# Eight gated residual stages of attention, low-rank adapters and feed-forward networks

A Trainium2 kernel in raw Bass, and a series of changes to it. Each change is traced through the code, then its result is given.

The activations `m.X`, eight blocks of 128 by 256, stay in SBUF while eight stages add gated updates to them. Each stage normalises the blocks in two groups of four: the vector engine takes moments, GpSimd forms `rstd`, and `norm.scale` writes the normalised blocks to `m.xn`, `m.xn_all` or work tiles and counts them in `norm.xn`. In most stages the PE transposes them and multiplies into PSUM banks, with operands split into high and low parts where `split_matmul` is used. The vector engine adds the gated result to `m.X` and counts blocks in `m.x_done`. Semaphores order the engines against each other: shared counters run on from stage to stage, and `m.step` with `m.wait_steps` orders dependent vector instructions.

## The inputs

The reference program's inputs, by name, type and shape:

~~~text
x: float32 [8, 128, 256]
ctx_2048: float32 [8, 128, 256]
mask_BxS2_bk0: bool [8, 128]
g_xattn: float32 [4]
g_ffn: float32 [4]
L0_xattn_Wq: float32 [256, 256]
L0_xattn_Wg: float32 [256, 256]
L0_xattn_bg: float32 [256]
L0_xattn_Wkv: float32 [512, 256]
L0_xattn_Wo: float32 [256, 256]
L0_ffn_Wr: float32 [256, 8]
L0_ffn_br: float32 [8]
L0_ffn_Wd: float32 [8, 256, 16]
L0_ffn_bd: float32 [8, 16]
L0_ffn_Wu: float32 [8, 16, 256]
L0_ffn_bu: float32 [8, 256]
L1_xattn_gamma: float32 []
L1_ffn_shared_w1: float32 [2, 256, 176]
L1_ffn_shared_b1: float32 [2, 176]
L1_ffn_shared_w2: float32 [2, 176, 256]
L1_ffn_shared_b2: float32 [2, 256]
L1_ffn_routed_w1: float32 [16, 256, 176]
L1_ffn_routed_b1: float32 [16, 176]
L1_ffn_routed_w2: float32 [16, 176, 256]
L1_ffn_routed_b2: float32 [16, 256]
L1_ffn_centroids: float32 [16, 256]
L1_ffn_bias: float32 [16]
L2_ffn_gate_w: float32 [704, 256]
L2_ffn_up_w: float32 [704, 256]
L2_ffn_down_w: float32 [256, 704]
L2_ffn_gate_s: float32 [704]
L2_ffn_up_s: float32 [704]
L2_ffn_down_s: float32 [256]
L3_xattn_w: float32 [256]
L3_xattn_u: float32 [256]
L3_ffn_router_w: float32 [8, 256]
L3_ffn_experts_down: float32 [8, 256, 16]
L3_ffn_experts_up: float32 [8, 16, 256]
~~~

## The kernel

This version passes the check below. Parts that the changes do not touch are left out, as marked.

~~~python
from contextlib import ExitStack
import numpy as np
import concourse.bass as bass
from concourse import mybir
ALU = mybir.AluOpType
ACT = mybir.ActivationFunctionType
F32 = mybir.dt.float32
F32R = mybir.dt.float32r
U8 = mybir.dt.uint8
AX_X = mybir.AxisListType.X
P = 128
NB = 8
D = 256
KC = D // P
G = 4
NG = NB // G
BIG = 3.0e38
LN_EPS = 1e-5
STAGES = 8
class Machine:
    def __init__(self, nc, ctx, dram):
        self.nc, self.ctx, self.dram = nc, ctx, dram
# ... lines 23 to 41 left out
        self.bank = [ctx.enter_context(nc.psum_tensor(f"bank{i}", [P, 512], F32)) for i in range(8)]
# ... lines 43 to 60 left out
    def step(self, instruction):
        instruction.then_inc(self.vector_steps, 1)
        self.steps += 1
    def wait_steps(self, dve):
        dve.wait_ge(self.vector_steps, self.steps)
    def sb(self, name, shape, dt=F32):
        return self.ctx.enter_context(self.nc.sbuf_tensor(name, shape, dt))
# ... lines 68 to 77 left out
    def sem(self, name):
        return self.ctx.enter_context(self.nc.semaphore(name))
    def x_at(self, stage, b):
        return NB * stage + b
CONST_COLS = 2 * P + 20
ARENA_F = 19000
ARENA_R = 9216
# ... lines 85 to 91 left out
class Norm:
    def __init__(self, m, stage):
        self.m, self.stage = m, stage
        self.passed = stage * NG
        self.mv, self.veps, self.rstd, self.xn = m.norm_mv, m.norm_veps, m.norm_rstd, m.norm_xn
    def xn_at(self, n):
        return G * self.passed + n
    def vector(self, dve, g, out):
        self.moments(dve, g)
        self.scale(dve, g, out)
    def moments(self, dve, g):
        m = self.m
        for j in range(G):
            if self.stage:
                dve.wait_ge(m.x_done, m.x_at(self.stage - 1, G * g + j + 1))
            else:
                dve.wait_ge(m.x_in[g], 16)
            m.step(dve.bn_stats(m.stats[:, j, :], m.X[:, G * g + j, :]))
        for j in range(G):
            m.wait_steps(dve)
            dve.bn_aggr(m.mv[:, j, :], m.stats[:, j, :]).then_inc(self.mv, 1)
    def scale(self, dve, g, out):
        m = self.m
        dve.wait_ge(self.rstd, self.passed + g + 1)
        for j in range(G):
            b = G * g + j
            dve.tensor_scalar(out(j), m.X[:, b, :], m.mv[:, j, 0:1], m.rstd[:, j:j + 1],
                              ALU.subtract, ALU.mult).then_inc(self.xn, 1)
    def gpsimd(self, pool, g):
        m = self.m
        pool.wait_ge(self.mv, self.xn_at(G * g + G))
        pool.tensor_scalar(m.veps[:, :], m.mv[:, :, 1], LN_EPS, None, ALU.add).then_inc(self.veps, 1)
        pool.wait_ge(self.veps, self.passed + g + 1)
        pool.tensor_tensor(m.rstd[:, :], m.veps[:, :], m.minus_half[:, 0:G], ALU.pow).then_inc(self.rstd, 1)
class Transposed:
# ... lines 127 to 133 left out
    def lo_at(self, groups):
        return KC * (self.passed + groups)
    def tensor(self, pe, g, xn):
        pe.wait_ge(self.norm.xn, self.norm.xn_at(G * g + G))
        for c in range(KC):
            for j in range(G):
                mm = pe.transpose(self.banks[g][c][:, j * P:(j + 1) * P], xn(j)[:, c * P:(c + 1) * P], self.m.ident)
        mm.then_inc(self.raw, 1)
# ... lines 142 to 147 left out
    def vector(self, dve, g):
        for c in range(KC):
            dve.wait_ge(self.hi_ready, KC * (self.passed + g) + c + 1)
            dve.tensor_tensor(self.lo(g, c), self.bank(g, c), f(self.hi(g, c)), ALU.subtract).then_inc(self.lo_ready, 1)
# ... lines 152 to 167 left out
def l0_attention(m, stage):
    HD = 16
# ... lines 170 to 172 left out
    W = m.work([P, KC, 5 * D])
# ... lines 174 to 269 left out
    def vector(dve, next_moments, next_head):
# ... lines 271 to 316 left out
        def outputs(g):
# ... lines 318 to 321 left out
            for j in range(G):
                dve.wait_ge(out_ready, G * g + j + 1)
                dve.scalar_tensor_tensor(m.X[:, G * g + j, :], out_bank(j), half_tg[:, 0:1], m.X[:, G * g + j, :],
                                         ALU.mult, ALU.add).then_inc(m.x_done, 1)
        for c in range(KC):
            dve.wait_ge(ct_hi_ready, c + 1)
            dve.tensor_tensor(ct_lo[:, c, :, :], m.CT[:, c, 0:G, :], f(ct_hi[:, c, :, :]), ALU.subtract).then_inc(ct_ready, 1)
        weights(0)
        norm.vector(dve, 0, lambda j: xn[0][:, j, :])
        weights(1)
        dve.wait_ge(m.tg_ready, 1)
        m.step(dve.tensor_scalar(half_tg[:, :], m.tg[:, 0:1], 0.5, None, ALU.mult))
        keys(0)
        for g in range(NG):
            queries(g)
            if g + 1 < NG:
                norm.vector(dve, g + 1, lambda j: xn[1][:, j, :])
            summaries(g)
            attention(g)
# ... lines 341 to 343 left out
    def tensor(pe):
        def w(name, c, n0=0, n1=None):
            a, b = cols[name]
            a, b = a + n0, b if n1 is None else a + n1
            return W_hi[:, c, a:b], W_lo[:, c, a:b]
        def keys(g):
# ... lines 350 to 358 left out
        def queries(g):
            xt.tensor(pe, g, lambda j: xn[g][:, j, :])
            pe.wait_ge(w_lo_ready, 2)
            pe.wait_ge(xt.lo_ready, xt.lo_at(g + 1))
# ... lines 363 to 371 left out
        def summaries(g):
            for j in range(G):
                pe.wait_ge(k_ready, G * g + (G if j < 2 else j + 1))
                pe.wait_ge(v_ready, G * g + (G if j < 2 else j + 1))
                if j >= 2:
                    pe.wait_ge(summary_ready, G * g + j - 1)
# ... lines 378 to 389 left out
        def outputs(g):
# ... lines 391 to 397 left out
            for j in range(G):
# ... lines 399 to 401 left out
                for c in range(KC):
                    mm = split_matmul(pe, out_bank(j), (gt_hi[:, j, c, :], gt_lo[:, j, c, :]), w("o", c), c == 0, c == KC - 1)
                mm.then_inc(out_ready, 1)
        pe.wait_ge(w_lo_ready, 1)
# ... lines 406 to 415 left out
def adapters(m, stage, name, first):
    E, R, K = 8, 16, 2
    BONUS = 3.0 * (1.0 - 1 / 625)
    ER = E * R
    s = lambda x: m.sem(f"{name}_{x}")
    gate = m.tg[:, 4:5] if first else m.tg[:, 7:8]
    norm = Norm(m, stage)
    xt = Transposed(m, [[m.bank[4], m.bank[5]], [m.bank[6], m.bank[7]]], norm,
                    lambda g, c: m.xt_hi[:, c, G * g:G * g + G, :], lambda g, c: m.xt_lo[:, c, G * g:G * g + G, :])
    W = m.sb(f"{name}_w", [P, KC, ER + E])
    W_hi = m.sb(f"{name}_w_hi", [P, KC, ER + E], F32R)
    W_lo = m.sb(f"{name}_w_lo", [P, KC, ER + E], F32R)
    up = m.sb(f"{name}_up", [P, D])
    if first:
        bias = m.sb(f"{name}_bias", [P, ER + E])
        up_bias = m.sb(f"{name}_up_bias", [E, D])
    per_group = lambda shape: [m.work(shape) for _ in range(NG)]
    xn = [m.xn, m.work([P, G, D])]
    proj = per_group([P, G, ER + E])
    logits = per_group([P, G, 2 * E])
    top = per_group([P, G, 8])
    chosen = per_group([P, G, 8])
    marked = per_group([P, G, 2 * E])
    mask = per_group([P, G, E])
    shifted = per_group([P, G, E])
    expd = per_group([P, G, E])
    kept = per_group([P, G, E])
    total = per_group([P, G])
    inv = per_group([P, G])
    weight = per_group([P, G, E])
    hidden = per_group([P, G, ER])
    hidden_t = per_group([P, G, P])
    weight_t = per_group([E, G, P])
    loaded, w_parts, pads = s("loaded"), s("w_parts"), s("pads")
    projected, proj_ready = s("projected"), s("proj")
    shifted_ready, exp_ready = s("shifted"), s("exp")
    hidden_ready = s("hidden")
    turned, turned_ready, out_ready = s("turned"), s("turned_copy"), s("out")
    proj_bank = lambda j: m.bank[j][:, 0:ER + E]
    turn_bank = lambda j: m.bank[6 + j % 2]
    out_bank = lambda j: m.bank[j][:, 0:D]
    LOADS = 4 if first else 2
    def load(sp):
        sp.dma_start(W[:, :, :], m.dram[f"{name}_w"].rearrange("p (c n) -> p c n", c=KC)).then_inc(loaded, 16)
        sp.dma_start(up[:, :], m.dram[f"{name}_up"]).then_inc(loaded, 16)
        if first:
            sp.dma_start(bias[:, :], m.dram[f"{name}_bias"].broadcast_to((P, ER + E))).then_inc(loaded, 16)
            sp.dma_start(up_bias[:, :], m.dram[f"{name}_up_bias"]).then_inc(loaded, 16)
    def gpsimd(pool):
        pool.wait_ge(loaded, 16 * LOADS)
        pool.tensor_copy(W_hi[:, :, :], W[:, :, :]).then_inc(w_parts, 1)
        pool.wait_ge(w_parts, 1)
        pool.tensor_tensor(W_lo[:, :, :], W[:, :, :], f(W_hi[:, :, :]), ALU.subtract).then_inc(w_parts, 1)
        norm.gpsimd(pool, 0)
        pool.wait_ge(m.x_done, m.x_at(stage, 0))
        for g in range(NG):
            pool.memset(logits[g][:, :, E:2 * E], -BIG).then_inc(pads, 1)
            pool.memset(chosen[g][:, :, :], -BIG).then_inc(pads, 1)
        norm.gpsimd(pool, 1)
    def scalar(act):
        def project(g):
            if not first:
                for j in range(G):
                    act.wait_ge(projected, G * g + j + 1)
                    act.activation(proj[g][:, j, :], proj_bank(j), ACT.Copy).then_inc(proj_ready, 1)
# ... lines 481 to 483 left out
        def turn(g):
            for j in range(G):
                act.wait_ge(turned, G * g + j + 1)
                act.activation(hidden_t[g][:, j, :], turn_bank(j)[:, 0:P], ACT.Copy).then_inc(turned_ready, 1)
                if first:
                    act.activation(weight_t[g][:, j, :], turn_bank(j)[0:E, D:D + P], ACT.Copy).then_inc(turned_ready, 1)
        act.wait_ge(m.x_done, m.x_at(stage, 0))
# ... lines 491 to 498 left out
    def head(dve):
        norm.scale(dve, 0, lambda j: xn[0][:, j, :])
    def vector(dve, next_moments, next_head):
        def project(g):
            if first:
                for j in range(G):
                    dve.wait_ge(projected, G * g + j + 1)
                    dve.tensor_tensor(proj[g][:, j, :], proj_bank(j), bias[:, :], ALU.add).then_inc(proj_ready, 1)
        def route(g):
            dve.wait_ge(proj_ready, G * g + G)
            dve.wait_ge(pads, 2 * NG)
            m.step(dve.tensor_scalar(logits[g][:, :, 0:E], proj[g][:, :, ER:ER + E], BONUS if first else 0.0, None, ALU.add))
            m.wait_steps(dve)
            for j in range(G):
                m.step(dve.max(top[g][:, j, :], logits[g][:, j, :]))
            m.wait_steps(dve)
            m.step(dve.tensor_copy(chosen[g][:, :, 0:K], top[g][:, :, 0:K]))
            dve.tensor_tensor(shifted[g][:, :, :], logits[g][:, :, 0:E], top[g][:, :, 0:1].broadcast_to((P, G, E)), ALU.subtract).then_inc(shifted_ready, 1)
            m.wait_steps(dve)
            for j in range(G):
                m.step(dve.match_replace(marked[g][:, j, :], chosen[g][:, j, :], logits[g][:, j, :], BIG))
            m.wait_steps(dve)
            m.step(dve.tensor_tensor(mask[g][:, :, :], marked[g][:, :, 0:E], logits[g][:, :, 0:E], ALU.not_equal))
            m.wait_steps(dve)
            dve.wait_ge(exp_ready, g + 1)
            m.step(dve.tensor_tensor(kept[g][:, :, :], expd[g][:, :, :], mask[g][:, :, :], ALU.mult))
            m.wait_steps(dve)
            m.step(dve.reduce_sum(total[g][:, :], kept[g][:, :, :], AX_X))
            m.wait_steps(dve)
            m.step(dve.reciprocal(inv[g][:, :], total[g][:, :]))
            m.wait_steps(dve)
            m.step(dve.tensor_tensor(weight[g][:, :, :], kept[g][:, :, :], inv[g][:, :].unsqueeze(2).broadcast_to((P, G, E)), ALU.mult))
            m.wait_steps(dve)
            for j in range(G):
                spread = weight[g][:, j, :].unsqueeze(2).broadcast_to((P, E, R))
                down = proj[g][:, j, 0:ER].rearrange("p (e r) -> p e r", e=E)
                into = hidden[g][:, j, :].rearrange("p (e r) -> p e r", e=E)
                if first:
                    dve.scalar_tensor_tensor(into, down, 0.0, spread, ALU.max, ALU.mult).then_inc(hidden_ready, 1)
                else:
                    dve.tensor_tensor(into, down, spread, ALU.mult).then_inc(hidden_ready, 1)
        def outputs(g):
            for j in range(G):
                b = G * g + j
                dve.wait_ge(out_ready, b + 1)
                dve.scalar_tensor_tensor(m.X[:, b, :], out_bank(j), gate, m.X[:, b, :], ALU.mult, ALU.add).then_inc(m.x_done, 1)
        norm.moments(dve, 1)
        xt.vector(dve, 0)
        norm.scale(dve, 1, lambda j: xn[1][:, j, :])
        dve.wait_ge(loaded, 16 * LOADS)
        project(0)
        if not first:
            dve.wait_ge(norm.xn, norm.xn_at(NB))
            for b in range(NB):
                m.step(dve.scalar_tensor_tensor(m.X[:, b, :], xn[b // G][:, b % G, :], gate, m.X[:, b, :], ALU.mult, ALU.add))
        xt.vector(dve, 1)
        route(0)
        project(1)
        route(1)
        outputs(0)
        next_moments(dve, 0)
        next_head(dve)
        outputs(1)
    def tensor(pe):
        def project(g):
            pe.wait_ge(xt.lo_ready, xt.lo_at(g + 1))
            for j in range(G):
                after(pe, proj_ready, G * (g - 1) + j + 1)
                for c in range(KC):
                    mm = split_matmul(pe, proj_bank(j), (m.xt_hi[:, c, G * g + j, :], m.xt_lo[:, c, G * g + j, :]), (W_hi[:, c, :], W_lo[:, c, :]), c == 0, c == KC - 1)
                mm.then_inc(projected, 1)
        def outputs(g):
            for j in range(G):
                pe.wait_ge(hidden_ready, G * g + j + 1)
                after(pe, turned_ready, (1 + first) * (G * g + j - 1))
                mm = pe.transpose(turn_bank(j)[:, 0:P], hidden[g][:, j, :], m.ident)
                if first:
                    mm = pe.transpose(turn_bank(j)[0:E, D:D + P], weight[g][:, j, :], m.ident)
                mm.then_inc(turned, 1)
            pe.wait_ge(proj_ready, NB)
            for j in range(G):
                pe.wait_ge(turned_ready, (1 + first) * (G * g + j + 1))
                if g:
                    pe.wait_ge(m.x_done, m.x_at(stage, G * (g - 1) + j + 1))
                mm = pe.matmul(out_bank(j), hidden_t[g][:, j, :], up[:, :], start=True, stop=not first)
                if first:
                    mm = pe.matmul(out_bank(j), weight_t[g][:, j, :], up_bias[:, :], start=False, stop=True)
                mm.then_inc(out_ready, 1)
        pe.wait_ge(w_parts, 2)
        pe.wait_ge(loaded, 16 * LOADS)
        pe.wait_ge(m.x_done, m.x_at(stage, 0))
        for g in range(NG):
            xt.tensor(pe, g, lambda j: xn[g][:, j, :])
            project(g)
        for g in range(NG):
            outputs(g)
    return {"load": load, "moments": norm.moments, "head": head, "gpsimd": gpsimd, "scalar": scalar, "vector": vector, "tensor": tensor}
def l1_attention(m, stage):
    H, HD, STACK = 8, 16, 48
    s = lambda x: m.sem(f"l1a_{x}")
    norm = Norm(m, stage)
    sel_raw = m.xn_all[:, :, :].rearrange("p b d -> p (b d)").rearrange("p (k q n) -> p k q n", k=4, q=4)
    sel = m.sb("l1a_sel", [P, 4, 4, P], F32R)
    gamma = m.sb("l1a_gamma", [P, 1])
# ... lines 603 to 613 left out
    PB = 3
# ... lines 615 to 628 left out
    scored, max_ready, max_turned, lower_ready, row_in = s("scored"), s("max"), s("max_turned"), s("lower"), s("row_in")
    lowered, exp_ready, p_split, summed = s("lowered"), s("exp"), s("p_split"), s("summed")
    out_sel_in, out_sel_ready, v_hi_ready = s("out_sel_in"), s("out_sel"), s("v_hi")
    taken, o_hi_ready, o_split, placed = s("taken"), s("o_hi"), s("o_split"), s("placed")
    k_bank, q_bank = [m.bank[2], m.bank[7]], [m.bank[3], m.bank[6]]
    LAG, LAG_V = 0, 3
# ... lines 635 to 646 left out
    def gpsimd(pool):
# ... lines 648 to 655 left out
        def low_parts(b):
            pool.wait_ge(k_hi_ready, b + 1)
            pool.tensor_tensor(k_lo[b % 2], m.CN[:, b, :], f(k_hi[b % 2]), ALU.subtract).then_inc(k_split, 1)
            pool.wait_ge(q_hi_ready, b + 1)
            pool.tensor_tensor(q_lo[:, b, :], m.xn_all[:, b, :], f(q_hi[:, b, :]), ALU.subtract).then_inc(q_split, 1)
        def value_parts(b):
            pool.wait_ge(v_hi_ready, b + 1)
# ... lines 663 to 678 left out
    def head(dve):
        dve.wait_ge(sel_ready, 1)
        norm.scale(dve, 0, lambda j: m.xn_all[:, j, :])
    def vector(dve, next_moments, next_head):
        norm.vector(dve, 1, lambda j: m.xn_all[:, G + j, :])
        dve.wait_ge(sel_in, 32)
        m.step(dve.tensor_tensor(scale[:, :], m.tg[:, 1:2], gamma[:, :], ALU.mult))
        m.wait_steps(dve)
        def queries(b):
            for half in range(2):
                dve.wait_ge(q_raw, 2 * b + half + 1)
                dve.tensor_copy(q_stack[b % 2][:, 2 * half:2 * half + 2, :], q_bank[half][:, :].rearrange("p (q n) -> p q n", q=2)).then_inc(q_stacked, 1)
        def largest(b, h):
            dve.wait_ge(scored, H * b + h + 1)
            dve.reduce_max(maxima[b % 2][:, :, 4 * (h % 2) + h // 2], m.bank[h % 2][:, :].rearrange("p (c n) -> p c n", c=KC), AX_X).then_inc(max_ready, 1)
        def lowering(b):
            dve.wait_ge(max_turned, b + 1)
            dve.tensor_scalar(lower[b % 2][:, :], m.bank[6][0:H, 0:D], -1.0, None, ALU.mult).then_inc(lower_ready, 1)
        def split_output(b):
            dve.wait_ge(o_hi_ready, b + 1)
            dve.tensor_tensor(o_lo[:, :, :], o_raw[:, :, :], f(o_hi[:, :, :]), ALU.subtract).then_inc(o_split, 1)
        def take(b, pair):
            dve.wait_ge(summed, H * b + 2 * pair + 2)
            after(dve, o_split, b)
            row = 2 * HD * pair
            dve.tensor_copy(o_raw[row:row + 2 * HD, :, :], m.bank[4 + pair % 2][0:2 * HD, :].rearrange("p (h n) -> p h n", h=2)).then_inc(taken, 1)
        def add(b):
            dve.wait_ge(placed, b + 1)
            m.step(dve.reciprocal(inv[:, :], m.bank[7][:, D:2 * D]))
            m.wait_steps(dve)
            m.step(dve.tensor_tensor(ratio[:, :], m.bank[7][:, 0:D], inv[:, :], ALU.mult))
            m.wait_steps(dve)
            dve.scalar_tensor_tensor(m.X[:, b, :], ratio[:, :], scale[:, 0:1], m.X[:, b, :], ALU.mult, ALU.add).then_inc(m.x_done, 1)
        for b in range(NB + 2):
            if b < NB:
                queries(b)
            if b >= 2:
                split_output(b - 2)
            for h in range(H):
                if b < NB:
                    largest(b, h)
                if 1 <= b <= NB and h > LAG_V and (h - LAG_V) % 2:
                    take(b - 1, (h - LAG_V) // 2)
            if b == NB:
                next_moments(dve, 0)
            if b == NB + 1:
                next_head(dve)
            if b >= 2:
                add(b - 2)
            if b < NB:
                lowering(b)
            if 1 <= b <= NB:
                for pair in range((H - LAG_V) // 2, H // 2):
                    take(b - 1, pair)
    def scalar(act):
# ... lines 734 to 737 left out
        def high_parts(b):
            after(act, k_raw, 2 * (b - 1))
            act.activation(k_hi[b % 2], m.CN[:, b, :], ACT.Copy).then_inc(k_hi_ready, 1)
            act.wait_ge(norm.xn, norm.xn_at(b + 1))
            act.activation(q_hi[:, b, :], m.xn_all[:, b, :], ACT.Copy).then_inc(q_hi_ready, 1)
        def value_high_parts(b):
            after(act, summed, H * (b - 1))
            act.activation(v_hi[:, b % 2, :, :, 0:HD], values(b), ACT.Copy).then_inc(v_hi_ready, 1)
        def keys(b):
# ... lines 747 to 750 left out
        def exps(b, heads):
            for h in heads:
                act.wait_ge(lowered, H * b + h + 1)
                after(act, summed, H * b + h + 1 - PB)
                n = (H * b + h) % PB
                for out in (p_hi[n], probs[:, n, :, :]):
# ... lines 757 to 778 left out
    def tensor(pe):
# ... lines 780 to 814 left out
        def products(b, h):
# ... lines 816 to 822 left out
            for k in range(KC):
                mm = split_matmul(pe, out, (v_hi[:, b % 2, k, h, :], v_lo[:, b % 2, k, h, :]), (p_hi[n][:, k, :], p_lo[n][:, k, :]),
                                  k == 0, k == KC - 1)
            mm.then_inc(summed, 1)
        def place(b):
            pe.wait_ge(out_sel_ready, 1)
# ... lines 829 to 856 left out
def feed_forward(m, stage, name, chunks, experts):
    E, NS, K = 16, 2, 4
    GE = E + NS
    s = lambda x: m.sem(f"{name}_{x}")
    norm = Norm(m, stage)
    xt = Transposed(m, [[m.bank[4], m.bank[5]], [m.bank[6], m.bank[7]]], norm,
                    lambda g, c: m.xt_hi[:, c, G * g:G * g + G, :], lambda g, c: m.xt_lo[:, c, G * g:G * g + G, :])
    gate = m.tg[:, 5:6] if experts else m.tg[:, 6:7]
    IN = 3 * P if experts else 4 * P
    COLS = IN + D
    LOADED = COLS + 1 if experts else COLS
# ... lines 868 to 871 left out
    h_lo = [m.work([P, NB, P], F32R) for _ in range(2)]
    summed = m.work([P, NB, D])
    w_in = [s("w_in_even"), s("w_in_odd")]
    cols_in, in_hi, in_lo, out_hi, out_lo = s("cols_in"), s("in_hi"), s("in_lo"), s("out_hi"), s("out_lo")
    h_raw, u_raw, h_ready, u_ready, gated_ready, h_hi_ready, h_lo_ready, used = s("h_raw"), s("u_raw"), s("h"), s("u"), s("gated"), s("h_hi"), s("h_lo"), s("used")
    if experts:
        cen = m.sb(f"{name}_cen", [P, KC, E])
        cen_hi = m.sb(f"{name}_cen_hi", [P, KC, E], F32R)
# ... lines 880 to 899 left out
        gates_lo, turned, gates_t_ready = s("gates_lo"), s("turned"), s("gates_t")
    else:
        scales = m.sb(f"{name}_scales", [P, 2, chunks])
        factors = m.sb(f"{name}_factors", [P, 2, chunks])
# ... lines 904 to 906 left out
    acc = lambda b: m.bank[4 + b // 2][:, (b % 2) * D:(b % 2 + 1) * D]
    side = lambda t: slice(G * t, G * t + G)
    wide = lambda bank: bank[:, :].rearrange("p (j n) -> p j n", j=G)
    raw, hi, lo = m.ring_raw, m.ring_hi, m.ring_lo
    is_first = lambda c: isinstance(c, int) and c == 0
    is_last = lambda c: isinstance(c, int) and c == chunks - 1
    def load(sp):
        if experts:
            for tile, what in ((cen, "cen"), (b2, "b2")):
                src = m.dram[f"{name}_{what}"]
                sp.dma_start(tile[:, :, :] if what == "cen" else tile[:, :], src.rearrange("p (c n) -> p c n", c=KC) if what == "cen" else src).then_inc(cols_in, 16)
            sp.dma_start(bias[:, :], m.dram[f"{name}_bias"].broadcast_to((P, E))).then_inc(cols_in, 16)
        else:
            sp.dma_start(scales[:, :, :], m.dram[f"{name}_scales"].rearrange("p (k n) -> p k n", k=2)).then_inc(cols_in, 16)
            sp.dma_start(out_scale[:, :], m.dram[f"{name}_out_scale"].broadcast_to((P, D))).then_inc(cols_in, 16)
# ... lines 922 to 927 left out
    def gpsimd(pool):
        norm.gpsimd(pool, 0)
        if experts:
            pool.wait_ge(cols_in, 48)
            for tile, h, l in ((cen[:, :, :], cen_hi[:, :, :], cen_lo[:, :, :]), (b2[:, :], b2_hi[:, :], b2_lo[:, :])):
# ... lines 933 to 944 left out
        def chunk(c, n):
            if not is_last(c):
                low_in(c + 1, 1 - n)
            pool.wait_ge(out_hi, c + 1)
# ... lines 949 to 951 left out
    def scalar(act):
# ... lines 953 to 958 left out
        for g in range(NG):
            xt.scalar(act, g)
        if experts:
            for g in range(NG):
                act.wait_ge(routed, g + 1)
# ... lines 964 to 967 left out
        def chunk(c, n):
            for t in range(2):
                act.wait_ge(h_raw, 2 * c + t + 1)
                after(act, gated_ready, 2 * (c - 1) + t + 1)
                if experts:
                    act.activation(hidden[:, side(t), :], wide(m.bank[t]), ACT.Relu, bias=raw[n][:, COLS:LOADED]).then_inc(h_ready, 1)
                else:
                    act.wait_ge(factors_ready, 1)
                    act.activation(hidden[:, side(t), :], wide(m.bank[t]), ACT.Tanh, scale=half[:, c:c + 1]).then_inc(h_ready, 1)
                    act.wait_ge(u_raw, 2 * c + t + 1)
                    act.activation(up[:, side(t), :], wide(m.bank[2 + t]), ACT.Copy, scale=factors[:, 1, c:c + 1]).then_inc(u_ready, 1)
            if not is_last(c):
                high_in(c + 1, 1 - n)
            after(act, used, c - 1)
            act.activation(hi[n][:, IN:COLS], raw[n][:, IN:COLS], ACT.Copy).then_inc(out_hi, 1)
            for t in range(2):
                act.wait_ge(gated_ready, 2 * c + t + 1)
                act.activation(h_hi[n][:, side(t), :], gated[:, side(t), :], ACT.Copy).then_inc(h_hi_ready, 1)
        over_chunks(act, chunks, chunk)
    def head(dve):
        norm.scale(dve, 0, lambda j: m.xn_all[:, j, :])
    def vector(dve, next_moments, next_head):
        dve.wait_ge(cols_in, 48 if experts else 32)
        if experts:
            m.step(dve.tensor_scalar(bias[:, :], bias[:, :], 0.5, None, ALU.add))
        else:
            m.step(dve.tensor_scalar(half[:, :], scales[:, 0, :], 0.5, None, ALU.mult))
            m.wait_steps(dve)
            dve.tensor_tensor(factors[:, 1, :], half[:, :], scales[:, 1, :], ALU.mult).then_inc(factors_ready, 1)
        norm.moments(dve, 1)
        xt.vector(dve, 0)
        norm.scale(dve, 1, lambda j: m.xn_all[:, G + j, :])
        xt.vector(dve, 1)
        if experts:
            dve.wait_ge(norm.xn, norm.xn_at(NB))
            for q in range(NB // 2):
                two = slice(2 * q, 2 * q + 2)
                m.step(dve.scalar_tensor_tensor(m.X[:, two, :], m.xn_all[:, two, :], gate, m.X[:, two, :], ALU.mult, ALU.add))
            dve.wait_ge(th_ready, NG)
            m.wait_steps(dve)
            dve.wait_ge(pads, 3)
            m.step(dve.scalar_tensor_tensor(score[:, :, 0:E], th[:, :, :], 0.5, bias[:, :].unsqueeze(1).broadcast_to((P, NB, E)), ALU.mult, ALU.add))
            m.wait_steps(dve)
            for b in range(NB):
                m.step(dve.max(top[:, b, :], score[:, b, :]))
            m.wait_steps(dve)
            m.step(dve.tensor_copy(chosen[:, :, 0:K], top[:, :, 0:K]))
            m.wait_steps(dve)
            for b in range(NB):
                m.step(dve.match_replace(marked[:, b, :], chosen[:, b, :], score[:, b, :], BIG))
            m.wait_steps(dve)
            m.step(dve.tensor_tensor(mask[:, :, :], marked[:, :, 0:E], score[:, :, 0:E], ALU.not_equal))
            m.wait_steps(dve)
            m.step(dve.tensor_tensor(kept[:, :, :], score[:, :, 0:E], mask[:, :, :], ALU.mult))
            m.wait_steps(dve)
            m.step(dve.reduce_sum(total[:, :], kept[:, :, :], AX_X))
            m.wait_steps(dve)
            m.step(dve.tensor_scalar(guarded[:, :], total[:, :], 1e-8, None, ALU.max))
            m.wait_steps(dve)
            m.step(dve.reciprocal(inv[:, :], guarded[:, :]))
            m.wait_steps(dve)
            m.step(dve.tensor_tensor(gates[:, :, 0:E], kept[:, :, :], inv[:, :].unsqueeze(2).broadcast_to((P, NB, E)), ALU.mult))
            m.wait_steps(dve)
            m.step(dve.tensor_copy(parts[:, :, 0, :], gates[:, :, :]))
            m.wait_steps(dve)
            dve.tensor_tensor(parts[:, :, 1, :], gates[:, :, :], f(parts[:, :, 0, :]), ALU.subtract).then_inc(gates_lo, 1)
        def chunk(c, n):
            for t in range(2):
                dve.wait_ge(h_ready, 2 * c + t + 1)
                after(dve, h_lo_ready, 2 * (c - 1) + t + 1)
                if experts:
                    dve.wait_ge(u_raw, 2 * c + t + 1)
                    dve.tensor_tensor(gated[:, side(t), :], wide(m.bank[2 + t]), hidden[:, side(t), :], ALU.mult).then_inc(gated_ready, 1)
                else:
                    dve.wait_ge(u_ready, 2 * c + t + 1)
                    m.step(dve.scalar_tensor_tensor(up[:, side(t), :], hidden[:, side(t), :], 1.0, up[:, side(t), :], ALU.add, ALU.mult))
                    m.wait_steps(dve)
                    dve.tensor_tensor(gated[:, side(t), :], wide(m.bank[t]), up[:, side(t), :], ALU.mult).then_inc(gated_ready, 1)
            for t in range(2):
                dve.wait_ge(h_hi_ready, 2 * c + t + 1)
                dve.tensor_tensor(h_lo[n][:, side(t), :], gated[:, side(t), :], f(h_hi[n][:, side(t), :]), ALU.subtract).then_inc(h_lo_ready, 1)
        over_chunks(dve, chunks, chunk)
        for q in range(NB // 2):
            if q == NB // 4:
                next_moments(dve, 0)
            dve.wait_ge(used, chunks + q)
            two = m.bank[4 + q][:, :].rearrange("p (j n) -> p j n", j=2)
            if not experts:
                m.step(dve.tensor_tensor(summed[:, 2 * q:2 * q + 2, :], two, out_scale[:, :].unsqueeze(1).broadcast_to((P, 2, D)), ALU.mult))
                m.wait_steps(dve)
                two = summed[:, 2 * q:2 * q + 2, :]
            dve.scalar_tensor_tensor(m.X[:, 2 * q:2 * q + 2, :], two, gate, m.X[:, 2 * q:2 * q + 2, :], ALU.mult, ALU.add).then_inc(m.x_done, 2)
        next_head(dve)
    def tensor(pe):
        pe.wait_ge(m.x_done, m.x_at(stage, 0))
        if experts:
            pe.wait_ge(small_parts, 4)
        for g in range(NG):
            xt.tensor(pe, g, lambda j: m.xn_all[:, G * g + j, :])
            if experts:
                pe.wait_ge(xt.lo_ready, xt.lo_at(g + 1))
                for j in range(G):
                    for c in range(KC):
                        mm = split_matmul(pe, m.bank[2 + g][:, j * E:(j + 1) * E], (m.xt_hi[:, c, G * g + j, :], m.xt_lo[:, c, G * g + j, :]),
                                          (cen_hi[:, c, :], cen_lo[:, c, :]), c == 0, c == KC - 1)
                mm.then_inc(routed, 1)
        def gates_by_expert():
            pe.wait_ge(gates_lo, 1)
            for g in range(NG):
                for j in range(G):
                    mm = pe.transpose(m.bank[2 + g][0:2 * GE, j * P:(j + 1) * P], f(parts[:, G * g + j, :, :]).rearrange("p k e -> p (k e)"), m.ident)
                mm.then_inc(turned, 1)
            pe.wait_ge(gates_t_ready, NG)
            for b in range(NB):
                pe.matmul(acc(b), gates_t[:, b, :], b2_hi[:, :], start=b % 2 == 0, stop=False, skip_group_check=True)
                pe.matmul(acc(b), gates_t[:, b, :], b2_lo[:, :], start=False, stop=False, skip_group_check=True)
        def hidden_products(n, t, half):
            for k in range(KC):
                w = slice((KC * half + k) * P, (KC * half + k + 1) * P)
                mm = split_matmul(pe, m.bank[2 * half + t][:, :], (hi[n][:, w], lo[n][:, w]), (m.xt_hi[:, k, side(t), :], m.xt_lo[:, k, side(t), :]), k == 0, k == KC - 1)
            mm.then_inc(u_raw if half else h_raw, 1)
        def spread_gates(c, n, t):
            after(pe, gated_ready, 2 * (c - 1) + t + 1)
            pe.matmul(m.bank[2 + t][:, :], hi[n][0:2 * GE, KC * P:(KC + 1) * P], gates_t[:, side(t), :], start=True, stop=True).then_inc(u_raw, 1)
        def first_products(c, n):
            pe.wait_ge(in_lo, c + 1)
            for t in range(2):
                after(pe, h_ready if experts else gated_ready, 2 * (c - 1) + t + 1)
                hidden_products(n, t, 0)
                if not experts:
                    after(pe, u_ready, 2 * (c - 1) + t + 1)
                    hidden_products(n, t, 1)
                elif not is_first(c):
                    spread_gates(c, n, t)
            if experts and is_first(c):
                gates_by_expert()
                for t in range(2):
                    spread_gates(c, n, t)
        def second_products(c, n):
            pe.wait_ge(out_lo, c + 1)
            for b in range(NB):
                if b % G == 0:
                    pe.wait_ge(h_lo_ready, 2 * c + b // G + 1)
                for part, (x, w) in enumerate(((h_lo, hi), (h_hi, lo), (h_hi, hi))):
                    start = not experts and is_first(c) and part == 0 and b % 2 == 0
                    mm = pe.matmul(acc(b), x[n][:, b, :], w[n][:, IN:COLS], start=start, stop=is_last(c) and part == 2, skip_group_check=True)
                if is_last(c) and b % 2:
                    mm.then_inc(used, 1)
            if not is_last(c):
                mm.then_inc(used, 1)
        def chunk(c, n):
            first_products(c, n)
            if not is_first(c):
                second_products(c - 1, 1 - n)
        pe.wait_ge(xt.lo_ready, xt.lo_at(NG))
# ... lines 1123 to 1125 left out
def l2_attention(m, stage):
    NEG = -1e30
# ... lines 1128 to 1133 left out
    valid_tg = m.sb("l2a_valid_tg", [P, NB])
    per_group = lambda shape: [m.work(shape) for _ in range(NG)]
    xn = [m.xn, m.work([P, G, D])]
    xt = per_group([P, KC, G, P])
    kept = per_group([P, G, P])
    masked = per_group([P, G, P])
    top = per_group([P, G])
    neg_top = per_group([P, G])
    expd = per_group([P, G, P])
    total = per_group([P, G])
    inv = per_group([P, G])
    weight = per_group([P, G])
    probs_t = per_group([P, G, P])
    mask_in, mask_ready = s("mask_in"), s("mask")
    xt_raw, xt_ready, scored, neg_ready = s("xt_raw"), s("xt"), s("scored"), s("neg")
# ... lines 1149 to 1171 left out
    def head(dve):
        norm.scale(dve, 0, lambda j: xn[0][:, j, :])
    def vector(dve, next_moments, next_head):
        norm.vector(dve, 1, lambda j: xn[1][:, j, :])
        dve.wait_ge(mask_ready, 1)
        m.step(dve.reduce_max(valid[:, :], mask[:, :, :], AX_X))
        m.wait_steps(dve)
        m.step(dve.tensor_scalar(valid_tg[:, :], valid[:, :], m.tg[:, 2:3], None, ALU.mult))
        for g in range(NG):
            dve.wait_ge(scored, g + 1)
            dve.wait_ge(mask_ready, 2)
            m.step(dve.scalar_tensor_tensor(kept[g][:, :, :], wide(m.bank[2]), 1.0 / 16.0, mask[:, G * g:G * g + G, :], ALU.mult, ALU.mult))
            m.wait_steps(dve)
            m.step(dve.tensor_tensor(masked[g][:, :, :], kept[g][:, :, :], below[:, G * g:G * g + G, :], ALU.add))
            m.wait_steps(dve)
            m.step(dve.reduce_max(top[g][:, :], masked[g][:, :, :], AX_X))
            m.wait_steps(dve)
            dve.tensor_scalar(neg_top[g][:, :], top[g][:, :], -1.0, None, ALU.mult).then_inc(neg_ready, 1)
        for g in range(NG):
            if g == NG - 1:
                next_moments(dve, 0)
            dve.wait_ge(exp_ready, G * g + G)
            m.step(dve.reciprocal(inv[g][:, :], total[g][:, :]))
            m.wait_steps(dve)
            m.step(dve.tensor_tensor(weight[g][:, :], inv[g][:, :], valid_tg[:, G * g:G * g + G], ALU.mult))
            m.wait_steps(dve)
            if g == NG - 1:
                next_head(dve)
            for j in range(G):
                b = G * g + j
                dve.wait_ge(out_ready, b + 1)
                dve.scalar_tensor_tensor(m.X[:, b, :], m.bank[4 + j][:, 0:D], weight[g][:, j:j + 1], m.X[:, b, :], ALU.mult, ALU.add).then_inc(m.x_done, 1)
    def tensor(pe):
        pe.wait_ge(m.ctx_in, 16)
        pe.wait_ge(m.cn_in, 16)
        pe.wait_ge(m.x_done, m.x_at(stage, 0))
        for g in range(NG):
            pe.wait_ge(norm.xn, norm.xn_at(G * g + G))
            after(pe, xt_ready, KC * g)
            for c in range(KC):
                for j in range(G):
                    mm = pe.transpose(m.bank[c][:, j * P:(j + 1) * P], xn[g][:, j, c * P:(c + 1) * P], m.ident)
            mm.then_inc(xt_raw, 1)
            pe.wait_ge(xt_ready, KC * g + KC)
            after(pe, neg_ready, g)
            for j in range(G):
                for c in range(KC):
                    mm = pe.matmul(m.bank[2][:, j * P:(j + 1) * P], xt[g][:, c, j, :], m.CT[:, c, G * g + j, :], start=c == 0, stop=c == KC - 1)
            mm.then_inc(scored, 1)
        for g in range(NG):
            after(pe, probs_ready, g)
            for j in range(G):
                pe.wait_ge(exp_ready, G * g + j + 1)
                mm = pe.transpose(m.bank[3][:, j * P:(j + 1) * P], expd[g][:, j, :], m.ident)
            mm.then_inc(turned, 1)
            pe.wait_ge(probs_ready, g + 1)
            for j in range(G):
                if g:
                    pe.wait_ge(m.x_done, m.x_at(stage, G * (g - 1) + j + 1))
                pe.matmul(m.bank[4 + j][:, 0:D], probs_t[g][:, j, :], m.CN[:, G * g + j, :], start=True, stop=True).then_inc(out_ready, 1)
    return {"load": load, "moments": norm.moments, "head": head, "gpsimd": gpsimd, "scalar": scalar, "vector": vector, "tensor": tensor}
def l3_attention(m, stage):
    T = P + 1
    NEG = -1e38
# ... lines 1236 to 1246 left out
    PIECES = NG * KC
# ... lines 1248 to 1310 left out
    def vector(dve, next_moments, next_head):
        norm.vector(dve, 1, lambda j: m.xn_all[:, G + j, :])
        dve.wait_ge(decay_ready, KC)
        dve.wait_ge(wu_in, 16)
        def front(n):
            w, u = wu[:, n % KC, 0:1], wu[:, n % KC, 1:2]
            dve.wait_ge(k_ready, n + 1)
            m.step(dve.tensor_tensor_scan(row(o, n), row(decay, n), row(k, n), NEG, ALU.add, ALU.max))
            m.wait_steps(dve)
            dve.scalar_tensor_tensor(here(fade, n), past(o, n), w, here(o, n), ALU.add, ALU.subtract).then_inc(diffs, 1)
            dve.scalar_tensor_tensor(of(lead, n), here(k, n), u, past(o, n), ALU.add, ALU.max).then_inc(diffs, 1)
            dve.wait_ge(diffs, 3 * n + 2)
            dve.scalar_tensor_tensor(of(e, n), here(k, n), u, of(lead, n), ALU.add, ALU.subtract).then_inc(diffs, 1)
        def back(n):
            dve.wait_ge(exps, 4 * n + 2)
            m.step(dve.tensor_tensor_scan(row(q_sum, n), row(fade, n), row(enter, n), 0.0, ALU.mult, ALU.add))
            dve.wait_ge(entered_ready, n + 1)
            dve.wait_ge(exps, 4 * n + 4)
            dve.tensor_tensor_scan(row(p_sum, n), row(fade, n), row(entered, n), 0.0, ALU.mult, ALU.add).then_inc(p_ready, 1)
            den = here(enter, n)
            m.wait_steps(dve)
            m.step(dve.tensor_tensor(den, of(a, n), past(q_sum, n), ALU.mult))
            m.wait_steps(dve)
            m.step(dve.tensor_tensor(den, den, of(e, n), ALU.add))
            m.wait_steps(dve)
            if n == PIECES - 1:
                next_moments(dve, 0)
            m.step(dve.reciprocal(den, den))
            m.wait_steps(dve)
            dve.wait_ge(pool_terms, 3 * n + 3)
            dve.tensor_tensor(of(a, n), here(fade, n), den, ALU.mult).then_inc(y_ready, 1)
            if n % KC == 0 and n:
                add(n // KC - 1)
        def add(g):
            for q in range(G // 2 * g, G // 2 * (g + 1)):
                dve.wait_ge(turned, q + 1)
                dve.scalar_tensor_tensor(m.X[:, 2 * q:2 * q + 2, :], m.bank[4 + q][:, :].rearrange("p (j n) -> p j n", j=2), m.tg[:, 3:4],
                                         m.X[:, 2 * q:2 * q + 2, :], ALU.mult, ALU.add).then_inc(m.x_done, 2)
        in_turn(front, back)
        next_head(dve)
        add(NG - 1)
    def tensor(pe):
        pe.wait_ge(m.x_done, m.x_at(stage, 0))
        for g in range(NG):
            pe.wait_ge(norm.xn, norm.xn_at(G * g + G))
            for c in range(KC):
                for j in range(G):
                    mm = pe.transpose(m.bank[2 * g + c][:, j * P:(j + 1) * P], m.xn_all[:, G * g + j, c * P:(c + 1) * P], m.ident)
            mm.then_inc(xt_raw, 1)
        for q in range(NB // 2):
            pe.wait_ge(y_ready, KC * (2 * q // G + 1))
            for j in range(2):
                for c in range(KC):
                    mm = pe.transpose(m.bank[4 + q][:, j * D + c * P:j * D + (c + 1) * P], a[c][:, 2 * q + j, :], m.ident)
            mm.then_inc(turned, 1)
# ... lines 1366 to 1504 left out
def kernel(**inputs):
# ... lines 1506 to 1509 left out
    dram = {name: nc.dram_tensor(f"in_{name}", v.shape, mybir.dt.from_np(v.dtype), kind="ExternalInput").ap() for name, v in arrays.items()}
    out = nc.dram_tensor("out_x", (NB, P, D), F32, kind="ExternalOutput").ap()
# ... lines 1512 to 1515 left out
~~~

## The check

Each version is built for the chip and then run in the instruction-level simulator with its race detector on. The run must end, and the outputs must be finite and agree with the reference within bounds. A version can fail by a data race (a PSUM bank conflict among them), a semaphore race, a deadlock, NaN or inf, wrong values, a read of memory that it has not written, or a refusal by the build. The simulator fills memory that was never written with NaN and refuses most reads of bytes that still belong to an earlier tile.

## Change 1, to the kernel above

~~~diff
--- before.py
+++ after.py
@@ -446,6 +446,7 @@
     hidden = per_group([P, G, ER])
     hidden_t = per_group([P, G, P])
     weight_t = per_group([E, G, P])
+    plus_x = per_group([P, G, D])
     loaded, w_parts, pads = s("loaded"), s("w_parts"), s("pads")
     projected, proj_ready = s("projected"), s("proj")
     shifted_ready, exp_ready = s("shifted"), s("exp")
@@ -541,7 +542,12 @@
             for j in range(G):
                 b = G * g + j
                 dve.wait_ge(out_ready, b + 1)
-                dve.scalar_tensor_tensor(m.X[:, b, :], out_bank(j), gate, m.X[:, b, :], ALU.mult, ALU.add).then_inc(m.x_done, 1)
+                if first:
+                    dve.scalar_tensor_tensor(m.X[:, b, :], out_bank(j), gate, m.X[:, b, :], ALU.mult, ALU.add).then_inc(m.x_done, 1)
+                else:
+                    m.step(dve.tensor_tensor(plus_x[g][:, j, :], out_bank(j), xn[g][:, j, :], ALU.add))
+                    m.wait_steps(dve)
+                    dve.scalar_tensor_tensor(m.X[:, b, :], plus_x[g][:, j, :], gate, m.X[:, b, :], ALU.mult, ALU.add).then_inc(m.x_done, 1)
         norm.moments(dve, 1)
         xt.vector(dve, 0)
         norm.scale(dve, 1, lambda j: xn[1][:, j, :])
@@ -999,10 +1005,6 @@
         norm.scale(dve, 1, lambda j: m.xn_all[:, G + j, :])
         xt.vector(dve, 1)
         if experts:
-            dve.wait_ge(norm.xn, norm.xn_at(NB))
-            for q in range(NB // 2):
-                two = slice(2 * q, 2 * q + 2)
-                m.step(dve.scalar_tensor_tensor(m.X[:, two, :], m.xn_all[:, two, :], gate, m.X[:, two, :], ALU.mult, ALU.add))
             dve.wait_ge(th_ready, NG)
             m.wait_steps(dve)
             dve.wait_ge(pads, 3)
@@ -1052,11 +1054,12 @@
                 next_moments(dve, 0)
             dve.wait_ge(used, chunks + q)
             two = m.bank[4 + q][:, :].rearrange("p (j n) -> p j n", j=2)
-            if not experts:
+            if experts:
+                m.step(dve.tensor_tensor(summed[:, 2 * q:2 * q + 2, :], two, m.xn_all[:, 2 * q:2 * q + 2, :], ALU.add))
+            else:
                 m.step(dve.tensor_tensor(summed[:, 2 * q:2 * q + 2, :], two, out_scale[:, :].unsqueeze(1).broadcast_to((P, 2, D)), ALU.mult))
-                m.wait_steps(dve)
-                two = summed[:, 2 * q:2 * q + 2, :]
-            dve.scalar_tensor_tensor(m.X[:, 2 * q:2 * q + 2, :], two, gate, m.X[:, 2 * q:2 * q + 2, :], ALU.mult, ALU.add).then_inc(m.x_done, 2)
+            m.wait_steps(dve)
+            dve.scalar_tensor_tensor(m.X[:, 2 * q:2 * q + 2, :], summed[:, 2 * q:2 * q + 2, :], gate, m.X[:, 2 * q:2 * q + 2, :], ALU.mult, ALU.add).then_inc(m.x_done, 2)
         next_head(dve)
     def tensor(pe):
         pe.wait_ge(m.x_done, m.x_at(stage, 0))
~~~

The experts `feed_forward` drops its early loop adding gated `m.xn_all` to `m.X` and adds `m.xn_all` into `summed` at the end; `adapters` without `first` adds `xn[g]` to `out_bank(j)` through a new `plus_x`. Two things are to be checked: whether `m.xn_all` still holds this stage's values at the final read, and whether `m.X` receives the gated `xn` term exactly once in `adapters`.

`head` writes blocks 0 to 3 of `m.xn_all`, and `norm.scale(dve, 1, lambda j: m.xn_all[:, G + j, :])` writes blocks 4 to 7. These eight instructions bring `norm.xn` to 8·stage + 8, and `xt.tensor` holds the PE for that count before `second_products` can run. The final reads follow `dve.wait_ge(used, chunks + q)`, and `second_products` raises `used`, so they come after the writes. `next_head(dve)` stands behind the loop, and `m.wait_steps(dve)` finishes each read before it. The final read gets this stage's values.

In `adapters` without `first`, the loop after `project(0)` still adds `gate` times `xn[b // G][:, b % G, :]` to each of the eight blocks of `m.X`. `outputs` then forms `plus_x` as `out_bank(j)` plus `xn[g][:, j, :]` and adds `gate` times that sum.

Each block ends as X + gate·(out + 2·xn), where the unchanged kernel computes X + gate·(out + xn). The waits are all in place, so the run ends with one gated `xn` too many in every block.

Verdict: it gives wrong values.

Result: the version gave wrong values.

~~~text
output 0 (8, 128, 256): relative error 2.897e-01 (under 2e-2 is asked for); farthest at (6, 67, 211): 20.85944175720215 for 15.903745651245117
~~~

## Change 2, to the kernel above

~~~diff
--- before.py
+++ after.py
@@ -999,10 +999,6 @@
         norm.scale(dve, 1, lambda j: m.xn_all[:, G + j, :])
         xt.vector(dve, 1)
         if experts:
-            dve.wait_ge(norm.xn, norm.xn_at(NB))
-            for q in range(NB // 2):
-                two = slice(2 * q, 2 * q + 2)
-                m.step(dve.scalar_tensor_tensor(m.X[:, two, :], m.xn_all[:, two, :], gate, m.X[:, two, :], ALU.mult, ALU.add))
             dve.wait_ge(th_ready, NG)
             m.wait_steps(dve)
             dve.wait_ge(pads, 3)
@@ -1052,11 +1048,12 @@
                 next_moments(dve, 0)
             dve.wait_ge(used, chunks + q)
             two = m.bank[4 + q][:, :].rearrange("p (j n) -> p j n", j=2)
-            if not experts:
+            if experts:
+                m.step(dve.tensor_tensor(summed[:, 2 * q:2 * q + 2, :], two, m.xn_all[:, 2 * q:2 * q + 2, :], ALU.add))
+            else:
                 m.step(dve.tensor_tensor(summed[:, 2 * q:2 * q + 2, :], two, out_scale[:, :].unsqueeze(1).broadcast_to((P, 2, D)), ALU.mult))
-                m.wait_steps(dve)
-                two = summed[:, 2 * q:2 * q + 2, :]
-            dve.scalar_tensor_tensor(m.X[:, 2 * q:2 * q + 2, :], two, gate, m.X[:, 2 * q:2 * q + 2, :], ALU.mult, ALU.add).then_inc(m.x_done, 2)
+            m.wait_steps(dve)
+            dve.scalar_tensor_tensor(m.X[:, 2 * q:2 * q + 2, :], summed[:, 2 * q:2 * q + 2, :], gate, m.X[:, 2 * q:2 * q + 2, :], ALU.mult, ALU.add).then_inc(m.x_done, 2)
         next_head(dve)
     def tensor(pe):
         pe.wait_ge(m.x_done, m.x_at(stage, 0))
~~~

In the experts `feed_forward`, the early loop that adds gated `m.xn_all` to `m.X` goes, with its wait on `norm.xn`, and `m.xn_all` is added to the bank into `summed` at the end. Two things are to be checked: whether the final reads of `m.xn_all` are ordered after the writes by `norm.scale`, and whether `m.xn_all` is left unchanged until those reads.

`norm.scale` raises `norm.xn` once per block, so all eight writes of `m.xn_all` are complete at 8·stage + 8. For g = 1 `xt.tensor` holds the PE at `pe.wait_ge(self.norm.xn, self.norm.xn_at(G * g + G))`, which is that count. `second_products` is defined and issued behind this loop. It raises `used` once per chunk before the last and four times in the last, at odd `b`. The vector engine's `dve.wait_ge(used, chunks + q)` therefore passes only after the PE has seen all eight writes, and the final reads are ordered without the removed wait.

Between the writes and those reads the vector stream writes routing tiles such as `score` and `kept`, then `gated` and `h_lo`; `next_moments(dve, 0)` writes `m.stats` and `m.mv`. `next_head(dve)`, which fills the next stage's normalised blocks, comes after the loop over `q`. No other printed line of `feed_forward` writes `m.xn_all`; its other view, `sel_raw`, belongs to `l1_attention`, a different stage. Each read of `m.xn_all` is an `m.step`, and `m.wait_steps(dve)` completes it before the add that uses `summed`. So `m.X` gains gate·(bank + xn) once per block, from unchanged values.

Verdict: it passes the check.

Result: the version passed the check.

## Change 3, on top of change 2

~~~diff
--- before.py
+++ after.py
@@ -446,6 +446,7 @@
     hidden = per_group([P, G, ER])
     hidden_t = per_group([P, G, P])
     weight_t = per_group([E, G, P])
+    plus_x = per_group([P, G, D])
     loaded, w_parts, pads = s("loaded"), s("w_parts"), s("pads")
     projected, proj_ready = s("projected"), s("proj")
     shifted_ready, exp_ready = s("shifted"), s("exp")
@@ -541,16 +542,17 @@
             for j in range(G):
                 b = G * g + j
                 dve.wait_ge(out_ready, b + 1)
-                dve.scalar_tensor_tensor(m.X[:, b, :], out_bank(j), gate, m.X[:, b, :], ALU.mult, ALU.add).then_inc(m.x_done, 1)
+                if first:
+                    dve.scalar_tensor_tensor(m.X[:, b, :], out_bank(j), gate, m.X[:, b, :], ALU.mult, ALU.add).then_inc(m.x_done, 1)
+                else:
+                    m.step(dve.tensor_tensor(plus_x[g][:, j, :], out_bank(j), xn[g][:, j, :], ALU.add))
+                    m.wait_steps(dve)
+                    dve.scalar_tensor_tensor(m.X[:, b, :], plus_x[g][:, j, :], gate, m.X[:, b, :], ALU.mult, ALU.add).then_inc(m.x_done, 1)
         norm.moments(dve, 1)
         xt.vector(dve, 0)
         norm.scale(dve, 1, lambda j: xn[1][:, j, :])
         dve.wait_ge(loaded, 16 * LOADS)
         project(0)
-        if not first:
-            dve.wait_ge(norm.xn, norm.xn_at(NB))
-            for b in range(NB):
-                m.step(dve.scalar_tensor_tensor(m.X[:, b, :], xn[b // G][:, b % G, :], gate, m.X[:, b, :], ALU.mult, ALU.add))
         xt.vector(dve, 1)
         route(0)
         project(1)
@@ -999,6 +1001,10 @@
         norm.scale(dve, 1, lambda j: m.xn_all[:, G + j, :])
         xt.vector(dve, 1)
         if experts:
+            dve.wait_ge(norm.xn, norm.xn_at(NB))
+            for q in range(NB // 2):
+                two = slice(2 * q, 2 * q + 2)
+                m.step(dve.scalar_tensor_tensor(m.X[:, two, :], m.xn_all[:, two, :], gate, m.X[:, two, :], ALU.mult, ALU.add))
             dve.wait_ge(th_ready, NG)
             m.wait_steps(dve)
             dve.wait_ge(pads, 3)
~~~

In `adapters` without `first`, the residual moves from the early loop into `outputs` through `plus_x`, and the experts `feed_forward` regains its early loop over `m.xn_all`. Two things are to be checked: whether the reads of `xn[g]` in `outputs` are ordered after the writes by `norm.scale`, and whether `m.X` receives the gated `m.xn_all` term exactly once in `feed_forward`.

In `adapters` the PE runs `xt.tensor` for both groups before it calls `outputs`. The second call waits for `norm.xn` at 8·stage + 8, that is, for all eight writes by `norm.scale`. The PE's `outputs` raises `out_ready`, and the vector engine's `dve.wait_ge(out_ready, b + 1)` precedes each read of `xn[g][:, j, :]`. `next_head(dve)` follows `outputs(0)`, whose four reads of `m.xn` have each been closed by `m.wait_steps(dve)`. The reads are ordered, and `m.X` gets gate·(out + xn) once there.

In the experts `feed_forward` the version it starts from already forms `summed` as the bank plus `m.xn_all[:, 2 * q:2 * q + 2, :]` and adds `gate` times it to `m.X`. The restored loop over `two` adds `gate` times the same `m.xn_all` blocks earlier, for all four pairs.

Each block therefore receives gate·(bank + 2·xn) in place of gate·(bank + xn). The early loop has its wait on `norm.xn`, so the run ends, and the later stages normalise and extend a wrong `m.X`.

Verdict: it gives wrong values.

Result: the version gave wrong values.

~~~text
output 0 (8, 128, 256): relative error 3.281e-01 (under 2e-2 is asked for); farthest at (4, 70, 119): -14.208745956420898 for -9.319232940673828
~~~

## Change 4, on top of change 2

~~~diff
--- before.py
+++ after.py
@@ -446,6 +446,7 @@
     hidden = per_group([P, G, ER])
     hidden_t = per_group([P, G, P])
     weight_t = per_group([E, G, P])
+    plus_x = per_group([P, G, D])
     loaded, w_parts, pads = s("loaded"), s("w_parts"), s("pads")
     projected, proj_ready = s("projected"), s("proj")
     shifted_ready, exp_ready = s("shifted"), s("exp")
@@ -541,14 +542,18 @@
             for j in range(G):
                 b = G * g + j
                 dve.wait_ge(out_ready, b + 1)
-                dve.scalar_tensor_tensor(m.X[:, b, :], out_bank(j), gate, m.X[:, b, :], ALU.mult, ALU.add).then_inc(m.x_done, 1)
+                if first:
+                    dve.scalar_tensor_tensor(m.X[:, b, :], out_bank(j), gate, m.X[:, b, :], ALU.mult, ALU.add).then_inc(m.x_done, 1)
+                else:
+                    m.step(dve.tensor_tensor(plus_x[g][:, j, :], out_bank(j), xn[g][:, j, :], ALU.add))
+                    m.wait_steps(dve)
+                    dve.scalar_tensor_tensor(m.X[:, b, :], plus_x[g][:, j, :], gate, m.X[:, b, :], ALU.mult, ALU.add).then_inc(m.x_done, 1)
         norm.moments(dve, 1)
         xt.vector(dve, 0)
         norm.scale(dve, 1, lambda j: xn[1][:, j, :])
         dve.wait_ge(loaded, 16 * LOADS)
         project(0)
         if not first:
-            dve.wait_ge(norm.xn, norm.xn_at(NB))
             for b in range(NB):
                 m.step(dve.scalar_tensor_tensor(m.X[:, b, :], xn[b // G][:, b % G, :], gate, m.X[:, b, :], ALU.mult, ALU.add))
         xt.vector(dve, 1)
~~~

In `adapters` without `first`, `outputs` now adds `xn[g]` to `out_bank(j)` through a new `plus_x`, and the early loop over `m.X` stays but loses its wait on `norm.xn`. Two things are to be checked: whether the early loop reads `xn` only after the writes by `norm.scale` have completed, and whether `m.X` receives the gated `xn` term exactly once.

`norm.scale(dve, 1, lambda j: xn[1][:, j, :])` writes `xn[1]` and signals `norm.xn`. The vector stream then has `dve.wait_ge(loaded, 16 * LOADS)`, which counts DMAs, and `project(0)`, whose body is under `if first:`. The loop follows: b = 0 to 3 read `xn[0]`, and b = 4 reads `xn[1][:, 0, :]`. The wait on `hi_ready` in `xt.vector(dve, 0)` lies before the write, and that of `xt.vector(dve, 1)` lies after the loop. So nothing orders the read at b = 4 after the write of the same tile, and the race detector stops there.

Seven vector instructions lie between that write and its read. The Trainium skill's page "VectorE: DVE Perf Modes" reports that one intervening instruction already removes a stale read, so by that measurement this race breaks the check's rule without giving a stale read on a chip.

The second place is also at fault: the loop adds gated `xn`, and `outputs` adds it again through `plus_x`, giving gate·(out + 2·xn). The race is met first, since values are compared only after the run.

Verdict: it fails with a data race.

Result: the version failed with a data race.

~~~text
RaceCondition: Single-core race (core 0)
READ(arena_f) without proper synchronization with prior op WRITE(arena_f) which is DVE instruction #760, but this READ is only synchronized with DVE instructions through #757.
Prior Instruction I-2787 : DVE TensorScalarPtr wait:S[norm_rstd]>=16 out=[dt.float32@arena_f_set:[[19000, 128], [1, 256]]] in=[dt.float32@X_set+1024:[[2048, 128], [1, 256]], dt.float32@mv_set:[[8, 128], [1, 1]], dt.float32@rstd_set:[[4, 128], [1, 1]]] op0=AluOpType.subtract reverse0=False op1=AluOpType.mult reverse1=False apply_transpose=False is_tensor_scalar_addr=False is_scalar_tensor_tensor=False is_tensor_tensor_scan=False negate_second_output=False  update:S[norm_xn]++1
[cut]
~~~

## Change 5, on top of change 2

~~~diff
--- before.py
+++ after.py
@@ -446,6 +446,7 @@
     hidden = per_group([P, G, ER])
     hidden_t = per_group([P, G, P])
     weight_t = per_group([E, G, P])
+    plus_x = per_group([P, G, D])
     loaded, w_parts, pads = s("loaded"), s("w_parts"), s("pads")
     projected, proj_ready = s("projected"), s("proj")
     shifted_ready, exp_ready = s("shifted"), s("exp")
@@ -541,16 +542,17 @@
             for j in range(G):
                 b = G * g + j
                 dve.wait_ge(out_ready, b + 1)
-                dve.scalar_tensor_tensor(m.X[:, b, :], out_bank(j), gate, m.X[:, b, :], ALU.mult, ALU.add).then_inc(m.x_done, 1)
+                if first:
+                    dve.scalar_tensor_tensor(m.X[:, b, :], out_bank(j), gate, m.X[:, b, :], ALU.mult, ALU.add).then_inc(m.x_done, 1)
+                else:
+                    m.step(dve.tensor_tensor(plus_x[g][:, j, :], out_bank(j), xn[g][:, j, :], ALU.add))
+                    m.wait_steps(dve)
+                    dve.scalar_tensor_tensor(m.X[:, b, :], plus_x[g][:, j, :], gate, m.X[:, b, :], ALU.mult, ALU.add).then_inc(m.x_done, 1)
         norm.moments(dve, 1)
         xt.vector(dve, 0)
         norm.scale(dve, 1, lambda j: xn[1][:, j, :])
         dve.wait_ge(loaded, 16 * LOADS)
         project(0)
-        if not first:
-            dve.wait_ge(norm.xn, norm.xn_at(NB))
-            for b in range(NB):
-                m.step(dve.scalar_tensor_tensor(m.X[:, b, :], xn[b // G][:, b % G, :], gate, m.X[:, b, :], ALU.mult, ALU.add))
         xt.vector(dve, 1)
         route(0)
         project(1)
~~~

In `adapters` without `first`, the early loop adding gated `xn` to `m.X` goes, with its wait on `norm.xn`, and `outputs` adds `xn[g]` to `out_bank(j)` through a new `plus_x`. Two things are to be checked: whether the reads of `xn[g]` in `outputs` are ordered after the writes by `norm.scale`, and whether `plus_x` fits in the space `m.work` hands out.

In `adapters` the PE issues `xt.tensor` for g = 0 and 1 before `outputs`, and the second waits for `norm.xn` at 8·stage + 8, one count for each write by `norm.scale`. The PE's `outputs` raises `out_ready`, and `dve.wait_ge(out_ready, b + 1)` stands before each read of `xn[g][:, j, :]`. That read thus follows all eight writes. `next_head(dve)` comes after `outputs(0)`, whose reads of `m.xn` are closed by `m.wait_steps(dve)`; `outputs(1)` reads the work tile `xn[1]`. The same wait orders `plus_x` before the add, and `m.X` gets the gated `xn` once.

`plus_x` is two tiles of 4·256 floats, 2048 per partition. The other `m.work` requests of `adapters` come to 5904: 1024 for `xn[1]`, 1088 for `proj`, 1024 each for `hidden`, `hidden_t` and `weight_t`, and 720 for routing tiles. Both variants (11808), `l2_attention` (7208 in the printed lines) and `W` of `l0_attention` (2560) exceed `ARENA_F = 19000` in a kernel that builds, so stages share the arena. One stage's 7952 fits. `plus_x` is written after `out_ready`, which the PE raises behind its `pe.wait_ge(m.x_done, m.x_at(stage, 0))`, so the stage before has added all its blocks by then.

Verdict: it passes the check.

Result: the version passed the check.

## Change 6, to the kernel above

~~~diff
--- before.py
+++ after.py
@@ -446,6 +446,7 @@
     hidden = per_group([P, G, ER])
     hidden_t = per_group([P, G, P])
     weight_t = per_group([E, G, P])
+    plus_x = per_group([P, G, D])
     loaded, w_parts, pads = s("loaded"), s("w_parts"), s("pads")
     projected, proj_ready = s("projected"), s("proj")
     shifted_ready, exp_ready = s("shifted"), s("exp")
@@ -999,7 +1000,6 @@
         norm.scale(dve, 1, lambda j: m.xn_all[:, G + j, :])
         xt.vector(dve, 1)
         if experts:
-            dve.wait_ge(norm.xn, norm.xn_at(NB))
             for q in range(NB // 2):
                 two = slice(2 * q, 2 * q + 2)
                 m.step(dve.scalar_tensor_tensor(m.X[:, two, :], m.xn_all[:, two, :], gate, m.X[:, two, :], ALU.mult, ALU.add))
~~~

The change allocates `plus_x` in `adapters` without using it, and removes the wait on `norm.xn` before the early loop in the experts `feed_forward` that adds gated `m.xn_all` to `m.X`. Two things are to be checked: whether `plus_x` fits in the space `m.work` hands out, and whether an earlier wait orders that loop after every write of `m.xn_all` by `norm.scale`.

`plus_x` asks for two tiles of 4·256 floats, 2048 per partition. The other `m.work` requests in `adapters` add up to 5904: 1024 for `xn[1]`, 1088 for `proj`, 3072 for `hidden`, `hidden_t` and `weight_t`, and 720 for routing tiles. Both variants (11808), `l2_attention` (7208 in the printed lines) and `W` of `l0_attention` (2560) already exceed `ARENA_F = 19000` in the kernel that builds, so stages share the space. One stage's 7952 fits.

In `feed_forward`, `xt.tensor` for g = 1 holds the PE until `norm.xn` reaches 8·stage + 8, all eight writes of `m.xn_all`, and then transposes into banks 6 and 7. `xt.vector(dve, 1)`, directly before the loop, waits for `hi_ready` and reads those banks through `self.bank(g, c)`.

The vector engine's earlier waits, on `cols_in`, `m.x_done`, its own steps, `rstd` and group 0's `hi_ready`, do not depend on these transposes. The unchanged kernel makes that bank read under the race detector and passes, so `hi_ready` carries their completion, and with it the eight writes. The loop stays ordered.

Verdict: it passes the check.

Result: the version passed the check.
